# A change to a kernel

A Trainium2 kernel in Tile for eight cores. Each change is traced through the code before it is run; then its result is given, and at the end why.

## The inputs

From the reference program:

~~~python
kernel_name = 'mk_recurrent_d1_jaxref_r4_e20291'
~~~

The reference program's inputs, by name, type and shape, before any split over the cores:

~~~text
L0_attn_x: bfloat16 [4, 2048, 256]
L0_attn_W_in: bfloat16 [256, 264]
L0_attn_b_in: bfloat16 [264]
L0_attn_W_g: bfloat16 [264, 8]
L0_attn_b_g: bfloat16 [8]
L0_attn_W_out: bfloat16 [264, 256]
L0_attn_b_out: bfloat16 [256]
L0_ffn_wg: bfloat16 [32, 256]
L0_ffn_w1: bfloat16 [32, 256, 256]
L0_ffn_w2: bfloat16 [32, 256, 256]
L0_ffn_w3: bfloat16 [32, 256, 256]
L0_ffn_sw1: bfloat16 [256, 256]
L0_ffn_sw2: bfloat16 [256, 256]
L0_ffn_sw3: bfloat16 [256, 256]
~~~

## The kernel

This version passes the check below. Parts that the changes do not touch are left out, as marked.

~~~python
from concourse import mybir
import concourse.bass as bass
from concourse.libnrt import PhysicalAddress, logical_to_physical_core_id
from concourse.replica_groups import get_dma_mask_from_physical
BF = mybir.dt.bfloat16
F16 = mybir.dt.float16
F32 = mybir.dt.float32
U16 = mybir.dt.uint16
U32 = mybir.dt.uint32
I32 = mybir.dt.int32
OP = mybir.AluOpType
AF = mybir.ActivationFunctionType
AX = mybir.AxisListType
NT = 8
E = 32
NG = 4
W = 48
GS = E * W
GC = GS // 128
GP = GS + 16
NBD = 4
NC = NG * GC + 1
DB = NG * GS
CAP = 1280
XD = NG * GP
NW = NG * W
def input_shard_spec():
    return {"L0_attn_x": (("core_a", "core_b"), "hbm", None)}
def kernel(tc, ins, outs):
    nc = tc.nc
    V, S, P, T, SY = nc.vector, nc.scalar, nc.gpsimd, nc.tensor, nc.sync
# ... lines 32 to 35 left out
    with tc.tile_pool(name="c", bufs=1) as cp, \
         tc.tile_pool(name="k", bufs=3) as kp, \
         tc.tile_pool(name="ph", bufs=4, space=bass.MemoryType.PSUM) as php, \
         tc.tile_pool(name="po", bufs=2, space=bass.MemoryType.PSUM) as pop, \
         tc.tile_pool(name="pm", bufs=2, space=bass.MemoryType.PSUM) as pmp:
        def big(name):
            return php.tile([128, 512], F32, name=name, tag="big")
        def mid(name):
            return pmp.tile([128, 512], F32, name=name, tag="mid")
        def c(shape, dt, name):
            return cp.tile(shape, dt, name=name)
        x_sb = c([128, NT, 256], BF, "x_sb")
# ... lines 48 to 50 left out
        S.dma_start(out=wg_sb[:], in_=g("L0_ffn_wg"))
        wpc = tc.tile_pool(name="w", bufs=1)
        wp = wpc.__enter__()
        w13 = wp.tile([128, E, 2, 512], BF, name="w13")
        w2 = wp.tile([128, E, 2, 256], BF, name="w2")
        def load_experts(e0):
            for ee in range(e0, e0 + 4, 2):
                pr = slice(ee, ee + 2)
                SY.dma_start(out=w13[:, pr, :, 0:256], in_=g("L0_ffn_w1")[pr].rearrange("e (k p) h -> p (e k) h", p=128))
                SY.dma_start(out=w13[:, pr, :, 256:512], in_=g("L0_ffn_w3")[pr].rearrange("e (k p) h -> p (e k) h", p=128))
            es = slice(e0, e0 + 4)
            SY.dma_start(out=w2[:, es], in_=g("L0_ffn_w2")[es].rearrange("e (k p) h -> p (e k) h", p=128))
# ... lines 63 to 84 left out
        for e0 in range(4, E, 4):
            load_experts(e0)
        def iota(shape, pattern, dt, name, base=0, cm=0):
            t = c(shape, dt, name)
            P.iota(t[:], pattern, base=base, channel_multiplier=cm, allow_small_or_imprecise_dtypes=True)
            return t
        rp = tc.tile_pool(name="r", bufs=1)
        r = rp.__enter__()
        order = tc.manual_schedule(engines={mybir.EngineType.DVE, mybir.EngineType.PE, mybir.EngineType.Activation, mybir.EngineType.Pool})
        order.__enter__()
        io128 = iota([128, 128], [[1, 128]], F16, "io128")
        pidx = iota([128, 1], [[0, 1]], F32, "pidx", cm=1)
        ident = c([128, 128], BF, "ident")
# ... lines 98 to 110 left out
        onesf = c([128, NG * E], F32, "onesf")
        P.memset(onesf[:], 1.0)
        ovp = c([128, NG * E + 1], F32, "ovp")
        P.memset(ovp[:], 0.0)
        K2 = iota([128, NG, 2, E], [[-GS, NG], [0, 2], [-W, E]], F32, "K2", base=DB - W)
        pay = c([128, 40], F32, "pay")
# ... lines 117 to 120 left out
        ioE = c([128, GC + 1, 32], F16, "ioE")
        P.iota(ioE[:, 0:GC, :], [[128, GC], [GS, NG], [0, 8]], base=0, channel_multiplier=0, allow_small_or_imprecise_dtypes=True)
        P.memset(ioE[:, GC, :], float(DB))
        ioP = iota([128, 128, 8], [[1, 128], [0, 8]], F16, "ioP")
        tokb = iota([128, NT, 4], [[128, NT], [0, 4]], F16, "tokb", cm=1)
        tokl = iota([128, NG, 2, 4], [[0, NG], [128, 2], [0, 4]], F16, "tokl", cm=1)
        g1536 = iota([128, NT, 4], [[GS, NG], [0, 8]], F32, "g1536")
        pi_i = iota([128, 1], [[0, 1]], I32, "pi_i", cm=1)
        io16 = iota([128, 8], [[16, 8]], F16, "io16")
        io_m16 = iota([128, 8, 16], [[0, 8], [1, 16]], F16, "io_m16")
        stx = c([33, 1024], BF, "stx")
        sq = c([128, NT], F32, "sq")
        sqj = kp.tile([128, 512], BF, name="sqj", tag="ash", bufs=2)
        for t in range(NT):
            S.activation(sqj[:, 0:256], x_sb[:, t, :], AF.Square, accum_out=sq[:, t:t + 1])
        wgt = c([128, 3, 2, 33], BF, "wgt")
        V.memset(wgt[:], 0.0)
        V.memset(wgt[:, 0, :, 32:33], 1.0)
        wgf = r.tile([128, 2, 32], F32, name="wgf")
# ... lines 140 to 142 left out
        wgb = r.tile([128, 2, 32], BF, name="wgb")
# ... lines 144 to 152 left out
        xT = c([128, 2, 1024], BF, "xT")
        for h in range(2):
            for k in range(2):
                pt = big("pt")
                ptb = pt[:].bitcast(BF)
                for t in range(4):
                    T.transpose(ptb[:, 128 * t:128 * t + 128], x_sb[:, 4 * h + t, 128 * k:128 * k + 128], ident[:])
                V.tensor_copy(xT[:, k, 512 * h:512 * h + 512], ptb[:, 0:512])
        pm16 = c([128, 1], F32, "pm16")
        pd16 = c([128, 1], F32, "pd16")
        tmpi = c([128, 1], I32, "tmpi")
        V.tensor_scalar(tmpi[:, 0:1], pi_i[:], 15, None, OP.bitwise_and)
        V.tensor_copy(pm16[:], tmpi[:, 0:1])
        V.tensor_tensor(out=pd16[:], in0=pidx[:], in1=pm16[:], op=OP.subtract)
        sel16 = c([128, 128], F16, "sel16")
        V.tensor_scalar(sel16[:], io_m16[:].rearrange("p a b -> p (a b)"), pm16[:], None, OP.is_equal)
        ph1 = c([128, 1, 8], F16, "ph1")
        V.tensor_scalar(ph1[:, 0, :], io16[:], pd16[:], None, OP.is_equal)
        pl = mid("pl")
        lg = c([128, NT, E], F32, "lg")
        m8 = c([128, NT, 8], F32, "m8")
# ... lines 174 to 187 left out
        rstd = c([128, NT], F32, "rstd")
        nmr = c([128, NT], F32, "nmr")
        P.tensor_scalar(ve[:], sq[:], 1.0 / 256, 1e-5, OP.mult, OP.add)
        P.tensor_tensor(out=nmr[:], in0=mean[:], in1=mean[:], op=OP.mult)
        P.tensor_tensor(out=ve[:], in0=ve[:], in1=nmr[:], op=OP.subtract)
        P.tensor_tensor(out=rstd[:], in0=ve[:], in1=mhalf[:], op=OP.pow)
        P.tensor_tensor(out=nmr[:], in0=mean[:], in1=rstd[:], op=OP.mult)
# ... lines 195 to 197 left out
        for t in range(NT):
            if t % 3 == 2:
                P.tensor_scalar(xn[:, t, :], x_sb[:, t, :], rstd[:, t:t + 1], nmr[:, t:t + 1], OP.mult, OP.add)
            else:
                S.activation(xn[:, t, :], x_sb[:, t, :], AF.Identity, bias=nmr[:, t:t + 1], scale=rstd[:, t:t + 1])
        winT = c([128, 2, 256], BF, "winT")
        winT2 = c([8, 256], BF, "winT2")
        pwt = big("pwt")
        for ck in range(2):
# ... lines 207 to 222 left out
        P.memset(e32[:, 32:33], 1.0)
        ei = c([128, NT, 4], BF, "ei")
        V.tensor_copy(ei[:], i8[:, :, 0:4])
        oh = r.tile([128, NT, E, 4], BF, name="oh")
        V.tensor_tensor(out=oh[:], in0=ioek[:].unsqueeze(1).to_broadcast([128, NT, E, 4]),
                        in1=ei[:].unsqueeze(2).to_broadcast([128, NT, E, 4]), op=OP.is_equal)
        M2 = r.tile([128, NT, E, 2], BF, name="M2")
        V.tensor_tensor(out=M2[:], in0=oh[:, :, :, 0:2], in1=oh[:, :, :, 2:4], op=OP.add)
        M = r.tile([128, NT, E], BF, name="M")
        V.tensor_tensor(out=M[:], in0=M2[:, :, :, 0], in1=M2[:, :, :, 1], op=OP.add)
        M4 = M[:].rearrange("p (g t) e -> p g t e", t=2)
        pcnt = mid("pcnt")
        for t in range(2):
            T.matmul(pcnt[:, 0:NG * E], lhsT=ones[:], rhs=M4[:, :, t, :], start=(t == 0), stop=(t == 1))
        def prefix(dst, extra):
            dv = dst[:, 0:256].rearrange("p (g t e) -> p g t e", t=2, e=E)
            T.matmul(dst[:, 0:256], lhsT=tri[:], rhs=M[:].rearrange("p t e -> p (t e)"), start=True, stop=False)
            if extra:
                T.matmul(dst[:, 0:256], lhsT=ones16[:], rhs=baser[:].rearrange("p t e -> p (t e)"), start=False, stop=False)
            T.matmul(dv[:, :, 1, :], lhsT=ones[:], rhs=M4[:, :, 0, :], start=False, stop=True)
            return dv
        posv = prefix(big("pos"), False)
        pos2v = prefix(big("pos2"), True)
        posS = r.tile([128, NG, 2, E], F32, name="posS")
        S.activation(posS[:], posv, AF.Copy, scale=32768.0)
        bc = lambda ap: ap.unsqueeze(2).to_broadcast([128, NG, 2, E])
        cell = c([128, NG, E], F32, "cell")
        V.tensor_copy(cell[:].rearrange("p g e -> p (g e)"), pcnt[:, 0:NG * E])
        V.tensor_reduce(pay[:, 0:E], cell[:].rearrange("p g e -> p e g"), AX.X, OP.add)
        allp = c([128, 8, 40], F32, "allp")
        with tc.collective(replica_groups=[list(range(8))], shared_outs=[allp[:]], sems=1) as cc:
            (recv,) = cc.sems
            cc.remote_dma_broadcast_einops(allp[:], pay[:], remote_sem=recv, repeat="R p f -> S p R f")
            cc.wait_inc(recv, 16, acquire=[allp[:]])
        tab = c([128, 1024, 2], BF, "tab")
        for h in range(2):
            for k in range(2):
                pt = big("pt2")
# ... lines 261 to 290 left out
        SY.dma_start(out=wout2[0:8, :], in_=g("L0_attn_W_out")[256:264, :])
        for h in range(2):
            SY.dma_start(out=x_sb[:, 4 * h:4 * h + 4, :], in_=x[512 * h:512 * h + 512, :].rearrange("(n p) d -> p n d", p=128))
        d4 = r.tile([128, NT, 4], F32, name="d4")
        P.tensor_tensor(out=d4[:], in0=m8[:, :, 0:4], in1=m8[:, :, 0:1].to_broadcast([128, NT, 4]), op=OP.subtract)
        P.tensor_tensor(out=d4[:], in0=d4[:], in1=rstd[:].unsqueeze(2).to_broadcast([128, NT, 4]), op=OP.mult)
        dz = lg
        P.tensor_tensor(out=dz[:], in0=lg[:], in1=m8[:, :, 0:1].to_broadcast([128, NT, E]), op=OP.subtract)
        P.tensor_tensor(out=dz[:], in0=dz[:], in1=rstd[:].unsqueeze(2).to_broadcast([128, NT, E]), op=OP.mult)
        S.activation(d4[:], d4[:], AF.Exp)
        S.activation(dz[:], dz[:], AF.Exp)
        nb = r.tile([128, NG * E], I32, name="nb")
        s1 = r.tile([128, NG, 2, E], F32, name="s1")
        V.tensor_scalar(nb[:], cell[:].rearrange("p g e -> p (g e)"), 31.0 - W, 0.0, OP.add, OP.max)
        V.tensor_scalar(nb[:], nb[:], 0x7E0, None, OP.bitwise_and)
        V.tensor_tensor_scan(ovp[:, 1:], onesf[:], nb[:], 0.0, OP.mult, OP.add)
        D = r.tile([128, NG, 2, E], F32, name="D")
        V.tensor_tensor(out=D[:], in0=K2[:], in1=bc(ovp[:, 0:NG * E].rearrange("p (g e) -> p g e", e=E)), op=OP.add)
        V.scalar_tensor_tensor(s1[:], posv, float(W), D[:], OP.is_ge, OP.mult)
        V.tensor_tensor(out=s1[:], in0=s1[:], in1=pos2v, op=OP.add)
        s1v = s1[:].rearrange("p g t e -> p (g t) e")
        sm = r.tile([128, NT, E, 4], F32, name="sm", tag="sh")
        V.tensor_tensor(out=sm[:], in0=oh[:], in1=s1v.unsqueeze(3).to_broadcast([128, NT, E, 4]), op=OP.mult)
        slot = r.tile([128, NT, 4], I32, name="slot")
        with nc.allow_low_precision(reason="one nonzero term per sum, small integers"):
            V.tensor_reduce(slot[:], sm[:].rearrange("p t e k -> p t k e"), AX.X, OP.add)
        slf = slot[:].rearrange("p a b -> p (a b)")
        pci = r.tile([128, 2, 32], I32, name="pci")
        V.tensor_scalar(pci[:, 0, :], slf, 127, None, OP.bitwise_and)
        V.tensor_scalar(pci[:, 1, :], slf, 0x3F80, None, OP.bitwise_and)
        pc = r.tile([128, 2, 32], F16, name="pc")
        V.tensor_copy(pc[:], pci[:])
        Eb = r.tile([128, GC + 1, 32], F16, name="Eb")
        V.tensor_tensor(out=Eb[:], in0=ioE[:], in1=pc[:, 1, :].unsqueeze(1).to_broadcast([128, GC + 1, 32]), op=OP.is_equal)
        Rt0 = r.tile([128, GC + 1, 32], F16, name="Rt0", tag="sh")
        Rt = r.tile([128, GC + 1, 32], F16, name="Rt")
        V.tensor_tensor(out=Rt0[:, 0:GC], in0=Eb[:, 0:GC], in1=tokl[:].rearrange("p a b c -> p (a b c)").unsqueeze(1).to_broadcast([128, GC, 32]), op=OP.mult)
        V.tensor_tensor(out=Rt0[:, GC], in0=Eb[:, GC], in1=tokb[:].rearrange("p a b -> p (a b)"), op=OP.mult)
        PP = r.tile([128, 4, 128, 8], F16, name="PP")
        for q in range(4):
            V.tensor_tensor(out=PP[:, q], in0=ioP[:], in1=pc[:, 0, 8 * q:8 * q + 8].unsqueeze(1).to_broadcast([128, 128, 8]), op=OP.is_equal)
        gate = c([8, 1024], F32, "gate")
        u = c([8, 1024], BF, "u")
        for h in range(2):
            hs_ = slice(512 * h, 512 * h + 512)
            si = kp.tile([8, 512], BF, name="si", tag="ash", bufs=2)
# ... lines 337 to 343 left out
            S.activation(u[:, hs_], gate[:, hs_], AF.Copy, bias=0.5, scale=-0.5)
            S.activation(gate[:, hs_], gate[:, hs_], AF.Copy, bias=0.5, scale=0.5)
            S.activation(si[:], psi[0:8, :], AF.Identity, bias=bsi[:])
            P.tensor_tensor(out=u[:, hs_], in0=si[:], in1=u[:, hs_], op=OP.mult)
        hs = c([128, 2, 1024], BF, "hs")
        def shared_up(h):
            ts = slice(512 * h, 512 * h + 512)
            for hk in range(2):
                p1 = big("p1")
                p3 = big("p3")
                for k in range(2):
                    T.matmul(p1[:], lhsT=sw13[:, k, 128 * hk:128 * hk + 128], rhs=tab[:, ts, k], start=(k == 0), stop=(k == 1))
                for k in range(2):
                    T.matmul(p3[:], lhsT=sw13[:, k, 256 + 128 * hk:256 + 128 * hk + 128], rhs=tab[:, ts, k], start=(k == 0), stop=(k == 1))
                a = kp.tile([128, 512], BF, name="ash", bufs=2)
                S.activation(a[:], p1[:], AF.Silu)
                if h:
                    V.tensor_tensor(out=hs[:, hk, ts], in0=p3[:], in1=a[:], op=OP.mult)
                else:
                    S.copy(hs[:, hk, ts], p3[:])
                    P.tensor_tensor(out=hs[:, hk, ts], in0=hs[:, hk, ts], in1=a[:], op=OP.mult)
        shared_up(0)
        def lists(dst, rt):
            for q in range(32):
                gq = q // 8
                T.matmul(dst[:, gq * (GC + 1):(gq + 1) * (GC + 1)], lhsT=PP[:, gq, :, q % 8], rhs=rt[:, :, q], start=(q % 8 == 0), stop=(q % 8 == 7))
            return dst[:, 0:NG * (GC + 1)].rearrange("p (g c) -> p g c", c=GC + 1)
        pL = lists(mid("pL"), Rt0)
        T2 = r.tile([128, NC, 8], F16, name="T2")
        V.tensor_tensor(out=T2[:, 0:NC - 1, :].rearrange("p (g c) f -> p g c f", g=NG), in0=pL[:, :, 0:GC].unsqueeze(3).to_broadcast([128, NG, GC, 8]),
                        in1=ph1[:].unsqueeze(1).to_broadcast([128, NG, GC, 8]), op=OP.mult)
        ldyn = c([128, 1], F32, "ldyn")
        V.tensor_reduce(ldyn[:], pL[:, :, GC], AX.X, OP.add)
        V.tensor_scalar(T2[:, NC - 1, :], ph1[:, 0, :], ldyn[:], None, OP.mult)
        pI = mid("pI")
        T.matmul(pI[:, 0:NC * 8], lhsT=sel16[:], rhs=T2[:].rearrange("p a b -> p (a b)"), start=True, stop=True)
        idx = c([128, NC * 8 + 16], U16, "idx")
        P.memset(idx[:, NC * 8:], 0)
        V.tensor_copy(idx[:, 0:NC * 8], pI[:, 0:NC * 8])
        P.memset(stx[:], 0.0)
        P.memset(stx[32:33, :], 1.0)
        xe = c([128, XD + 144, 2], BF, "xe")
        tabu = tab[:].rearrange("p n k -> p (n k)").bitcast(U32).rearrange("p (n k) -> p n k", k=1)
        xeu = xe[:].rearrange("p n k -> p (n k)").bitcast(U32).rearrange("p (n k) -> p n k", k=1)
        for h in range(2):
            for gg in range(NG):
                o, n = h * GS // 2, GS // 2
                P.indirect_copy(xeu[:, gg * GP + o:gg * GP + o + n, :], tabu[:, 256 * gg:256 * gg + 256, :], idx[:, (gg * GS + o) // 16:(gg * GS + o + n) // 16], True)
        P.indirect_copy(xeu[:, XD:XD + 132, :], tabu, idx[:, DB // 16:DB // 16 + 9], True)
        xev = xe[:, 0:XD, :].rearrange("p (g n) k -> p g n k", g=NG)
        P.memset(xev[:, :, GS:, :], 0.0)
        shared_up(1)
        den = r.tile([128, NT], F32, name="den")
        Z = r.tile([128, NT], F32, name="Z")
        V.tensor_reduce(den[:], d4[:], AX.X, OP.add)
        V.tensor_reduce(Z[:], dz[:], AX.X, OP.add)
        V.scalar_tensor_tensor(den[:], Z[:], 1e-9, den[:], OP.mult, OP.add)
        V.reciprocal(den[:], den[:])
        w4 = r.tile([128, NT, 4], F16, name="w4")
        V.tensor_tensor(out=w4[:], in0=d4[:], in1=den[:].unsqueeze(2).to_broadcast([128, NT, 4]), op=OP.mult)
        V.tensor_tensor(out=Rt[:], in0=Eb[:], in1=w4[:].rearrange("p a b -> p (a b)").unsqueeze(1).to_broadcast([128, GC + 1, 32]), op=OP.mult)
        pW = lists(mid("pW"), Rt)
        wL = c([128, NG, GC], F16, "wL")
        V.tensor_copy(wL[:], pW[:, :, 0:GC])
        wdyn = c([128, 1], F32, "wdyn")
        V.tensor_reduce(wdyn[:], pW[:, :, GC], AX.X, OP.add)
        ltm = c([128, 8, 8], F32, "ltm")
        V.tensor_scalar(ltm[:], dlt[:], 0.0, None, OP.is_gt)
        prm = c([128, 8, 8], F32, "prm")
        V.tensor_scalar(prm[:], dlt[:], 1.0, None, OP.is_equal)
        V.tensor_tensor(out=prm[:], in0=prm[:], in1=odd[:].rearrange("p a b c -> p (a b) c"), op=OP.mult)
        msk = c([128, 2, 8], F32, "msk")
        V.tensor_copy(msk[:, 0:1, :], ltm[:, bass.ds(pid, 1), :])
        V.tensor_copy(msk[:, 1:2, :], prm[:, bass.ds(pid, 1), :])
        eo = r.tile([1, NBD, NG * E], F32, name="eo")
        V.tensor_tensor(out=eo[:], in0=jr[:].unsqueeze(2).to_broadcast([1, NBD, NG * E]),
                        in1=ovp[0:1, 1:].unsqueeze(1).to_broadcast([1, NBD, NG * E]), op=OP.is_ge)
        ef = r.tile([1, NBD], F32, name="ef")
        V.tensor_reduce(ef[:], eo[:], AX.X, OP.add)
        efi = r.tile([1, NBD], I32, name="efi")
        V.tensor_scalar(efi[:], ef[:], float(NG * E - 1), None, OP.min)
        eid = c([1, NBD], I32, "eid")
        V.tensor_scalar(eid[:], efi[:], E - 1, None, OP.bitwise_and)
        sc1 = r.tile([8, 1024], F32, name="sc1", tag="sh")
        V.tensor_tensor_scan(sc1[:], gate[:], u[:], 0.0, OP.mult, OP.add)
        V.tensor_copy(pay[0:8, 32:33], sc1[:, 1023:1024])
        pay2 = c([8, 16], F32, "pay2")
        alls = c([8, 8, 16], F32, "alls")
        V.memset(pay2[:], 0.0)
# ... lines 433 to 438 left out
        V.tensor_tensor(out=ini8[:], in0=alls[:, :, 0], in1=msk[0:8, 1, :], op=OP.mult)
        ini = c([8, 1], F32, "ini")
        V.tensor_reduce(ini[:], ini8[:], AX.X, OP.add)
        sc2 = r.tile([8, 1024], F32, name="sc2", tag="sh")
        for h in range(4):
            hs_ = slice(256 * h, 256 * h + 256)
            V.tensor_tensor_scan(sc2[:, hs_], gate[:, hs_], u[:, hs_], ini[:] if h == 0 else sc2[:, 256 * h - 1:256 * h], OP.mult, OP.add)
        S.copy(stx[0:8, :], sc2[:])
        pfx3 = r.tile([128, E, 8], F32, name="pfx3")
        V.tensor_tensor(out=pfx3[:], in0=allp[:, :, 0:E].rearrange("p r e -> p e r"), in1=msk[:, 0:1, :].to_broadcast([128, E, 8]), op=OP.mult)
        pfx = c([128, E], F32, "pfx")
        V.tensor_reduce(pfx[:], pfx3[:], AX.X, OP.add)
        pfg = r.tile([128, NG, E], F32, name="pfg")
        P.tensor_scalar(pfg[:, 0, :], pfx[:], 32768.0, -32768.0 * (CAP - 1), OP.mult, OP.add)
        P.tensor_scalar(cell[:], cell[:], 32768.0, None, OP.mult)
        for gg in range(1, NG):
            P.tensor_tensor(out=pfg[:, gg, :], in0=pfg[:, gg - 1, :], in1=cell[:, gg - 1, :], op=OP.add)
        P.tensor_tensor(out=posS[:], in0=posS[:], in1=bc(pfg[:]), op=OP.add)
        P.tensor_scalar(posS[:], posS[:], 0.0, None, OP.max)
        P.tensor_tensor(out=posS[:], in0=posS[:], in1=s1[:], op=OP.add)
        sm2 = r.tile([128, NT, E, 4], F32, name="sm2", tag="sh")
        P.tensor_tensor(out=sm2[:], in0=oh[:], in1=posS[:].rearrange("p g t e -> p (g t) e").unsqueeze(3).to_broadcast([128, NT, E, 4]), op=OP.mult)
        gs = r.tile([128, NT, 4], F32, name="gs")
        V.tensor_reduce(gs[:], sm2[:].rearrange("p t e k -> p t k e"), AX.X, OP.add)
        V.tensor_tensor(out=gs[:], in0=gs[:], in1=g1536[:], op=OP.subtract)
        gf = r.tile([128, 32], F16, name="gf")
        V.tensor_scalar(gf[:], gs[:].rearrange("p a b -> p (a b)"), float(GS), None, OP.min)
        T3 = r.tile([128, 32, 8], F16, name="T3")
        V.tensor_tensor(out=T3[:], in0=gf[:].unsqueeze(2).to_broadcast([128, 32, 8]), in1=ph1[:].to_broadcast([128, 32, 8]), op=OP.mult)
        pJ = mid("pJ")
        T.matmul(pJ[:, 0:256], lhsT=sel16[:], rhs=T3[:].rearrange("p a b -> p (a b)"), start=True, stop=True)
        gidx = c([128, 256], U16, "gidx")
        V.tensor_copy(gidx[:], pJ[:, 0:256])
        pK = mid("pK")
        for gg in range(NG):
            T.matmul(pK[0:1, 4 * gg:4 * gg + 4], lhsT=gf[:, 8 * gg + 7:8 * gg + 8], rhs=ident16[:, 124:128], start=True, stop=True)
        gl = c([1, 16], I32, "gl")
        V.tensor_copy(gl[:], pK[0:1, 0:16])
        order.__exit__(None, None, None)
        rp.__exit__(None, None, None)
        opc = tc.tile_pool(name="o", bufs=1, reuse_waits="tile")
        o_ = opc.__enter__()
        wbc = o_.tile([128, NG, GS], F16, name="wbc")
        accx = o_.tile([128, NT, 256], BF, name="accx")
        P.memset(accx[:], 0.0)
        s_sb = xT[:].rearrange("p a b -> p (a b)").rearrange("p (t d) -> p t d", d=256)
        def attn_out(t):
            ps = mid("ps")
            tsl = slice(128 * t, 128 * t + 128)
            for k in range(2):
                T.matmul(ps[:, 0:256], lhsT=tab[:, tsl, k], rhs=wc[:, k, :], start=(k == 0), stop=False)
            T.matmul(ps[:, 0:256], lhsT=stx[:, tsl], rhs=wout2[:], start=False, stop=True)
            S.copy(s_sb[:, t, :], ps[:, 0:256])
        hTd = o_.tile([128, NBD, 2, 128], BF, name="hTd")
        V.memset(hTd[:], 0.0)
        ydyn = o_.tile([128, 256], BF, name="ydyn")
        Ow = o_.tile([128, NT, 128], BF, name="Ow")
        io1024 = o_.tile([128, 1024], F16, name="io1024")
        P.iota(io1024[:], [[1, 1024]], base=0, channel_multiplier=0, allow_small_or_imprecise_dtypes=True)
        V.tensor_scalar(Ow[:].rearrange("p a b -> p (a b)"), io1024[:], ldyn[:], None, OP.is_equal)
        def act_mul(p1, p3, n, o):
            a = kp.tile([128, 2 * NW], BF, name="a")
            S.activation(a[:, 0:n], p1[:, 0:n], AF.Silu)
            return a
        def up(e):
            p1, p3 = big("p1"), big("p3")
            for m, pp in ((0, p1), (1, p3)):
                for hk in range(2):
                    o = m * 256 + hk * 128
                    for k in range(2):
                        T.matmul(pp[:, NW * hk:NW * hk + NW], lhsT=w13[:, e, k, o:o + 128], rhs=xev[:, :, W * e:W * e + W, k], start=(k == 0), stop=(k == 1))
            hT = kp.tile([128, 2, NW], BF, name="hT")
            a = kp.tile([128, 2 * NW], BF, name="a")
            S.activation(a[:], p1[:, 0:2 * NW], AF.Silu)
            V.tensor_tensor(out=hT[:].rearrange("p a b -> p (a b)"), in0=p3[:, 0:2 * NW], in1=a[:], op=OP.mult)
            return hT
        def weights(cc):
            for gg in range(NG):
                pw = mid("pw")
                for i in range(4):
                    T.matmul(pw[:, 128 * i:128 * i + 128], lhsT=wL[:, gg, 4 * cc + i:4 * cc + i + 1].to_broadcast([128, 128]), rhs=ident16[:], start=True, stop=True)
                S.copy(wbc[:, gg, 512 * cc:512 * cc + 512], pw[:])
        def down(e, hT):
            po = pop.tile([128, 512], F32, name="po")
            for dk in range(2):
                for hk in range(2):
                    T.matmul(po[:, NW * dk:NW * dk + NW], lhsT=w2[:, e, hk, 128 * dk:128 * dk + 128], rhs=hT[:, hk, :], start=(hk == 0), stop=(hk == 1))
            y1 = kp.tile([128, NW], F32, name="y1")
            S.copy(y1[:], po[:, NW:2 * NW])
            for eng, dk, src in ((V, 0, po[:, 0:NW]), (P, 1, y1[:])):
                eng.tensor_tensor(out=xev[:, :, W * e:W * e + W, dk], in0=src.rearrange("p (g n) -> p g n", g=NG),
                                  in1=wbc[:, :, W * e:W * e + W], op=OP.mult)
        def dyn_up():
# ... lines 532 to 540 left out
            a = kp.tile([128, 2 * NW], BF, name="a")
# ... lines 542 to 546 left out
        def dyn_down(regs):
            po = pop.tile([128, 512], F32, name="po")
            for b in range(NBD):
                for hk in range(2):
                    T.matmul(po[:, 0:256], lhsT=hTd[:, b, hk, :], rhs=w2[:, bass.ds(regs[b], 1), hk, :],
                             start=(b == 0 and hk == 0), stop=(b == NBD - 1 and hk == 1))
            S.activation(ydyn[:], po[:, 0:256], AF.Copy, scale=wdyn[:])
# ... lines 554 to 564 left out
        for t in range(NT):
            attn_out(t)
        opc.__exit__(None, None, None)
        wpc.__exit__(None, None, None)
        epc = tc.tile_pool(name="ev", bufs=1, reuse_waits="tile")
        ep = epc.__enter__()
        every = ep.tile([128, NT, 8, 256], BF, name="every")
        mine = ep.tile([128, NT, 256], BF, name="mine")
        G = [ep.tile([128, 1024, 2], BF, name=f"G{gg}") for gg in range(NG)]
        for t in range(NT):
# ... lines 575 to 581 left out
            g2 = ep.tile([128, 2, 128, 2], BF, name="g2", bufs=3)
            gv = G[gg][:, 512 * t2:512 * t2 + 512, :].rearrange("p (k n) d -> p k n d", k=4)
            V.tensor_tensor(out=g2[:], in0=gv[:, 0:2], in1=gv[:, 2:4], op=OP.add)
            acc = pop.tile([128, 512], F32, name="acc", tag="po")
            tsl = slice(128 * t, 128 * t + 128)
            for hk in range(2):
                T.matmul(acc[:, 0:256], lhsT=hs[:, hk, tsl], rhs=sw2[:, hk, :], start=(hk == 0), stop=False)
            T.matmul(acc[:, 0:256], lhsT=ident[:], rhs=accx[:, t, :], start=False, stop=False)
            T.matmul(acc[:, 0:256], lhsT=Ow[:, t, :], rhs=ydyn[:], start=False, stop=False)
            for k in range(2):
                for d in range(2):
                    T.matmul(acc[:, 128 * d:128 * d + 128], lhsT=g2[:, k, :, d], rhs=ident[:], start=False, stop=(k == 1 and d == 1))
            gt = kp.tile([128, 256], BF, name="gt")
            S.activation(gt[:], acc[:, 0:256], AF.Silu)
# ... lines 596 to 598 left out
        NCH = 4
        TC = NT // NCH
# ... lines 601 to 625 left out
~~~

## The check

Each version is built for the chip and then run in the instruction-level simulator with its race detector on. The run must end, and the outputs must be finite and agree with the reference within bounds. A version can fail by a data race, a semaphore race, a deadlock, NaN or inf, wrong values, a read of memory that it has not written, or a refusal by the build. The simulator fills memory that was never written with NaN and refuses most reads of bytes that still belong to an earlier tile. Tile gives a tile its slot at its first write; tiles of one tag take their slots in the order in which the code first writes them, while other ready work may be reordered; a deadlock over slots is found when the kernel is built. The race detector takes semaphore waits and drains, with what follows from them, as order. Queue order serves between TensorE's matmuls and transposes, except in the row-tile case below; on another engine it does not order a compute instruction's write after an earlier compute instruction's read, whatever the distance. It also counts as data races, when nothing orders them, two engines on one PSUM bank and 32-partition quadrant, reads included; two matmuls from different row tiles of one tiling mode into one bank and quadrant; and two Pool instructions in which different Q7 cores both read or both write the same 16 partitions, the cores being counted from each operand's start partition. A wait on an engine's compute instruction covers its earlier compute instructions. Most reads of SBUF or PSUM bytes last written under another tensor's name are refused, padding included.

## Change 1, to the kernel above

~~~diff
--- before.py
+++ after.py
@@ -88,6 +88,8 @@
             t = c(shape, dt, name)
             P.iota(t[:], pattern, base=base, channel_multiplier=cm, allow_small_or_imprecise_dtypes=True)
             return t
+        rp1 = tc.tile_pool(name="r1", bufs=1)
+        r1 = rp1.__enter__()
         rp = tc.tile_pool(name="r", bufs=1)
         r = rp.__enter__()
         order = tc.manual_schedule(engines={mybir.EngineType.DVE, mybir.EngineType.PE, mybir.EngineType.Activation, mybir.EngineType.Pool})
@@ -124,15 +126,12 @@
         ioP = iota([128, 128, 8], [[1, 128], [0, 8]], F16, "ioP")
         tokb = iota([128, NT, 4], [[128, NT], [0, 4]], F16, "tokb", cm=1)
         tokl = iota([128, NG, 2, 4], [[0, NG], [128, 2], [0, 4]], F16, "tokl", cm=1)
+        t128 = iota([128, NT], [[128, NT]], F32, "t128")
         g1536 = iota([128, NT, 4], [[GS, NG], [0, 8]], F32, "g1536")
         pi_i = iota([128, 1], [[0, 1]], I32, "pi_i", cm=1)
         io16 = iota([128, 8], [[16, 8]], F16, "io16")
         io_m16 = iota([128, 8, 16], [[0, 8], [1, 16]], F16, "io_m16")
         stx = c([33, 1024], BF, "stx")
-        sq = c([128, NT], F32, "sq")
-        sqj = kp.tile([128, 512], BF, name="sqj", tag="ash", bufs=2)
-        for t in range(NT):
-            S.activation(sqj[:, 0:256], x_sb[:, t, :], AF.Square, accum_out=sq[:, t:t + 1])
         wgt = c([128, 3, 2, 33], BF, "wgt")
         V.memset(wgt[:], 0.0)
         V.memset(wgt[:, 0, :, 32:33], 1.0)
@@ -157,7 +156,11 @@
                 ptb = pt[:].bitcast(BF)
                 for t in range(4):
                     T.transpose(ptb[:, 128 * t:128 * t + 128], x_sb[:, 4 * h + t, 128 * k:128 * k + 128], ident[:])
-                V.tensor_copy(xT[:, k, 512 * h:512 * h + 512], ptb[:, 0:512])
+                (S.copy if k else V.tensor_copy)(xT[:, k, 512 * h:512 * h + 512], ptb[:, 0:512])
+        sq = c([128, NT], F32, "sq")
+        sqj = kp.tile([128, 512], BF, name="sqj", tag="ash", bufs=2)
+        for t in range(NT):
+            S.activation(sqj[:, 0:256], x_sb[:, t, :], AF.Square, accum_out=sq[:, t:t + 1])
         pm16 = c([128, 1], F32, "pm16")
         pd16 = c([128, 1], F32, "pd16")
         tmpi = c([128, 1], I32, "tmpi")
@@ -200,6 +203,14 @@
                 P.tensor_scalar(xn[:, t, :], x_sb[:, t, :], rstd[:, t:t + 1], nmr[:, t:t + 1], OP.mult, OP.add)
             else:
                 S.activation(xn[:, t, :], x_sb[:, t, :], AF.Identity, bias=nmr[:, t:t + 1], scale=rstd[:, t:t + 1])
+        d4 = r.tile([128, NT, 4], F32, name="d4")
+        P.tensor_tensor(out=d4[:], in0=m8[:, :, 0:4], in1=m8[:, :, 0:1].to_broadcast([128, NT, 4]), op=OP.subtract)
+        P.tensor_tensor(out=d4[:], in0=d4[:], in1=rstd[:].unsqueeze(2).to_broadcast([128, NT, 4]), op=OP.mult)
+        dz = lg
+        P.tensor_tensor(out=dz[:], in0=lg[:], in1=m8[:, :, 0:1].to_broadcast([128, NT, E]), op=OP.subtract)
+        P.tensor_tensor(out=dz[:], in0=dz[:], in1=rstd[:].unsqueeze(2).to_broadcast([128, NT, E]), op=OP.mult)
+        S.activation(d4[:], d4[:], AF.Exp)
+        S.activation(dz[:], dz[:], AF.Exp)
         winT = c([128, 2, 256], BF, "winT")
         winT2 = c([8, 256], BF, "winT2")
         pwt = big("pwt")
@@ -223,7 +234,7 @@
         P.memset(e32[:, 32:33], 1.0)
         ei = c([128, NT, 4], BF, "ei")
         V.tensor_copy(ei[:], i8[:, :, 0:4])
-        oh = r.tile([128, NT, E, 4], BF, name="oh")
+        oh = r1.tile([128, NT, E, 4], BF, name="oh")
         V.tensor_tensor(out=oh[:], in0=ioek[:].unsqueeze(1).to_broadcast([128, NT, E, 4]),
                         in1=ei[:].unsqueeze(2).to_broadcast([128, NT, E, 4]), op=OP.is_equal)
         M2 = r.tile([128, NT, E, 2], BF, name="M2")
@@ -243,8 +254,6 @@
             return dv
         posv = prefix(big("pos"), False)
         pos2v = prefix(big("pos2"), True)
-        posS = r.tile([128, NG, 2, E], F32, name="posS")
-        S.activation(posS[:], posv, AF.Copy, scale=32768.0)
         bc = lambda ap: ap.unsqueeze(2).to_broadcast([128, NG, 2, E])
         cell = c([128, NG, E], F32, "cell")
         V.tensor_copy(cell[:].rearrange("p g e -> p (g e)"), pcnt[:, 0:NG * E])
@@ -254,6 +263,36 @@
             (recv,) = cc.sems
             cc.remote_dma_broadcast_einops(allp[:], pay[:], remote_sem=recv, repeat="R p f -> S p R f")
             cc.wait_inc(recv, 16, acquire=[allp[:]])
+        nb = r.tile([128, NG * E], I32, name="nb")
+        s1 = r1.tile([128, NG, 2, E], F32, name="s1")
+        V.tensor_scalar(nb[:], cell[:].rearrange("p g e -> p (g e)"), 31.0 - W, 0.0, OP.add, OP.max)
+        V.tensor_scalar(nb[:], nb[:], 0x7E0, None, OP.bitwise_and)
+        V.tensor_tensor_scan(ovp[:, 1:], onesf[:], nb[:], 0.0, OP.mult, OP.add)
+        D = r.tile([128, NG, 2, E], F32, name="D")
+        V.tensor_tensor(out=D[:], in0=K2[:], in1=bc(ovp[:, 0:NG * E].rearrange("p (g e) -> p g e", e=E)), op=OP.add)
+        V.scalar_tensor_tensor(s1[:], posv, float(W), D[:], OP.is_ge, OP.mult)
+        V.tensor_tensor(out=s1[:], in0=s1[:], in1=pos2v, op=OP.add)
+        s1v = s1[:].rearrange("p g t e -> p (g t) e")
+        sm = r1.tile([128, NT, E, 4], F32, name="sm", tag="sh")
+        V.tensor_tensor(out=sm[:], in0=oh[:], in1=s1v.unsqueeze(3).to_broadcast([128, NT, E, 4]), op=OP.mult)
+        slot = r.tile([128, NT, 4], I32, name="slot")
+        with nc.allow_low_precision(reason="one nonzero term per sum, small integers"):
+            V.tensor_reduce(slot[:], sm[:].rearrange("p t e k -> p t k e"), AX.X, OP.add)
+        slf = slot[:].rearrange("p a b -> p (a b)")
+        pci = r.tile([128, 2, 32], I32, name="pci")
+        V.tensor_scalar(pci[:, 0, :], slf, 127, None, OP.bitwise_and)
+        V.tensor_scalar(pci[:, 1, :], slf, 0x3F80, None, OP.bitwise_and)
+        pc = r.tile([128, 2, 32], F16, name="pc")
+        V.tensor_copy(pc[:], pci[:])
+        Eb = r.tile([128, GC + 1, 32], F16, name="Eb")
+        V.tensor_tensor(out=Eb[:], in0=ioE[:], in1=pc[:, 1, :].unsqueeze(1).to_broadcast([128, GC + 1, 32]), op=OP.is_equal)
+        Rt0 = r1.tile([128, GC + 1, 32], F16, name="Rt0", tag="sh")
+        Rt = r.tile([128, GC + 1, 32], F16, name="Rt")
+        V.tensor_tensor(out=Rt0[:, 0:GC], in0=Eb[:, 0:GC], in1=tokl[:].rearrange("p a b c -> p (a b c)").unsqueeze(1).to_broadcast([128, GC, 32]), op=OP.mult)
+        V.tensor_tensor(out=Rt0[:, GC], in0=Eb[:, GC], in1=tokb[:].rearrange("p a b -> p (a b)"), op=OP.mult)
+        PP = r.tile([128, 4, 128, 8], F16, name="PP")
+        for q in range(4):
+            V.tensor_tensor(out=PP[:, q], in0=ioP[:], in1=pc[:, 0, 8 * q:8 * q + 8].unsqueeze(1).to_broadcast([128, 128, 8]), op=OP.is_equal)
         tab = c([128, 1024, 2], BF, "tab")
         for h in range(2):
             for k in range(2):
@@ -291,45 +330,12 @@
         SY.dma_start(out=wout2[0:8, :], in_=g("L0_attn_W_out")[256:264, :])
         for h in range(2):
             SY.dma_start(out=x_sb[:, 4 * h:4 * h + 4, :], in_=x[512 * h:512 * h + 512, :].rearrange("(n p) d -> p n d", p=128))
-        d4 = r.tile([128, NT, 4], F32, name="d4")
-        P.tensor_tensor(out=d4[:], in0=m8[:, :, 0:4], in1=m8[:, :, 0:1].to_broadcast([128, NT, 4]), op=OP.subtract)
-        P.tensor_tensor(out=d4[:], in0=d4[:], in1=rstd[:].unsqueeze(2).to_broadcast([128, NT, 4]), op=OP.mult)
-        dz = lg
-        P.tensor_tensor(out=dz[:], in0=lg[:], in1=m8[:, :, 0:1].to_broadcast([128, NT, E]), op=OP.subtract)
-        P.tensor_tensor(out=dz[:], in0=dz[:], in1=rstd[:].unsqueeze(2).to_broadcast([128, NT, E]), op=OP.mult)
-        S.activation(d4[:], d4[:], AF.Exp)
-        S.activation(dz[:], dz[:], AF.Exp)
-        nb = r.tile([128, NG * E], I32, name="nb")
-        s1 = r.tile([128, NG, 2, E], F32, name="s1")
-        V.tensor_scalar(nb[:], cell[:].rearrange("p g e -> p (g e)"), 31.0 - W, 0.0, OP.add, OP.max)
-        V.tensor_scalar(nb[:], nb[:], 0x7E0, None, OP.bitwise_and)
-        V.tensor_tensor_scan(ovp[:, 1:], onesf[:], nb[:], 0.0, OP.mult, OP.add)
-        D = r.tile([128, NG, 2, E], F32, name="D")
-        V.tensor_tensor(out=D[:], in0=K2[:], in1=bc(ovp[:, 0:NG * E].rearrange("p (g e) -> p g e", e=E)), op=OP.add)
-        V.scalar_tensor_tensor(s1[:], posv, float(W), D[:], OP.is_ge, OP.mult)
-        V.tensor_tensor(out=s1[:], in0=s1[:], in1=pos2v, op=OP.add)
-        s1v = s1[:].rearrange("p g t e -> p (g t) e")
-        sm = r.tile([128, NT, E, 4], F32, name="sm", tag="sh")
-        V.tensor_tensor(out=sm[:], in0=oh[:], in1=s1v.unsqueeze(3).to_broadcast([128, NT, E, 4]), op=OP.mult)
-        slot = r.tile([128, NT, 4], I32, name="slot")
-        with nc.allow_low_precision(reason="one nonzero term per sum, small integers"):
-            V.tensor_reduce(slot[:], sm[:].rearrange("p t e k -> p t k e"), AX.X, OP.add)
-        slf = slot[:].rearrange("p a b -> p (a b)")
-        pci = r.tile([128, 2, 32], I32, name="pci")
-        V.tensor_scalar(pci[:, 0, :], slf, 127, None, OP.bitwise_and)
-        V.tensor_scalar(pci[:, 1, :], slf, 0x3F80, None, OP.bitwise_and)
-        pc = r.tile([128, 2, 32], F16, name="pc")
-        V.tensor_copy(pc[:], pci[:])
-        Eb = r.tile([128, GC + 1, 32], F16, name="Eb")
-        V.tensor_tensor(out=Eb[:], in0=ioE[:], in1=pc[:, 1, :].unsqueeze(1).to_broadcast([128, GC + 1, 32]), op=OP.is_equal)
-        Rt0 = r.tile([128, GC + 1, 32], F16, name="Rt0", tag="sh")
-        Rt = r.tile([128, GC + 1, 32], F16, name="Rt")
-        V.tensor_tensor(out=Rt0[:, 0:GC], in0=Eb[:, 0:GC], in1=tokl[:].rearrange("p a b c -> p (a b c)").unsqueeze(1).to_broadcast([128, GC, 32]), op=OP.mult)
-        V.tensor_tensor(out=Rt0[:, GC], in0=Eb[:, GC], in1=tokb[:].rearrange("p a b -> p (a b)"), op=OP.mult)
-        PP = r.tile([128, 4, 128, 8], F16, name="PP")
-        for q in range(4):
-            V.tensor_tensor(out=PP[:, q], in0=ioP[:], in1=pc[:, 0, 8 * q:8 * q + 8].unsqueeze(1).to_broadcast([128, 128, 8]), op=OP.is_equal)
-        gate = c([8, 1024], F32, "gate")
+        posS = r1.tile([128, NG, 2, E], F32, name="posS")
+        S.activation(posS[:], posv, AF.Copy, scale=32768.0)
+        P.memset(stx[:], 0.0)
+        P.memset(stx[32:33, :], 1.0)
+        gate_f = c([128, 1024], F32, "gate")
+        gate = gate_f[0:8, :]
         u = c([8, 1024], BF, "u")
         for h in range(2):
             hs_ = slice(512 * h, 512 * h + 512)
@@ -345,6 +351,33 @@
             S.activation(gate[:, hs_], gate[:, hs_], AF.Copy, bias=0.5, scale=0.5)
             S.activation(si[:], psi[0:8, :], AF.Identity, bias=bsi[:])
             P.tensor_tensor(out=u[:, hs_], in0=si[:], in1=u[:, hs_], op=OP.mult)
+        def lists(dst, rt):
+            for q in range(32):
+                gq = q // 8
+                T.matmul(dst[:, gq * (GC + 1):(gq + 1) * (GC + 1)], lhsT=PP[:, gq, :, q % 8], rhs=rt[:, :, q], start=(q % 8 == 0), stop=(q % 8 == 7))
+            return dst[:, 0:NG * (GC + 1)].rearrange("p (g c) -> p g c", c=GC + 1)
+        pL = lists(mid("pL"), Rt0)
+        T2 = r.tile([128, NC, 8], F16, name="T2")
+        V.tensor_tensor(out=T2[:, 0:NC - 1, :].rearrange("p (g c) f -> p g c f", g=NG), in0=pL[:, :, 0:GC].unsqueeze(3).to_broadcast([128, NG, GC, 8]),
+                        in1=ph1[:].unsqueeze(1).to_broadcast([128, NG, GC, 8]), op=OP.mult)
+        ldyn = c([128, 1], F32, "ldyn")
+        V.tensor_reduce(ldyn[:], pL[:, :, GC], AX.X, OP.add)
+        V.tensor_scalar(T2[:, NC - 1, :], ph1[:, 0, :], ldyn[:], None, OP.mult)
+        pI = mid("pI")
+        T.matmul(pI[:, 0:NC * 8], lhsT=sel16[:], rhs=T2[:].rearrange("p a b -> p (a b)"), start=True, stop=True)
+        idx = c([128, NC * 8 + 16], U16, "idx")
+        P.memset(idx[:, NC * 8:], 0)
+        V.tensor_copy(idx[:, 0:NC * 8], pI[:, 0:NC * 8])
+        xe = c([128, XD + 144, 2], BF, "xe")
+        tabu = tab[:].rearrange("p n k -> p (n k)").bitcast(U32).rearrange("p (n k) -> p n k", k=1)
+        xeu = xe[:].rearrange("p n k -> p (n k)").bitcast(U32).rearrange("p (n k) -> p n k", k=1)
+        for h in range(4):
+            for gg in range(NG):
+                o, n = h * GS // 4, GS // 4
+                P.indirect_copy(xeu[:, gg * GP + o:gg * GP + o + n, :], tabu[:, 256 * gg:256 * gg + 256, :], idx[:, (gg * GS + o) // 16:(gg * GS + o + n) // 16], True)
+        P.indirect_copy(xeu[:, XD:XD + 132, :], tabu, idx[:, DB // 16:DB // 16 + 9], True)
+        xev = xe[:, 0:XD, :].rearrange("p (g n) k -> p g n k", g=NG)
+        P.memset(xev[:, :, GS:, :], 0.0)
         hs = c([128, 2, 1024], BF, "hs")
         def shared_up(h):
             ts = slice(512 * h, 512 * h + 512)
@@ -363,36 +396,6 @@
                     S.copy(hs[:, hk, ts], p3[:])
                     P.tensor_tensor(out=hs[:, hk, ts], in0=hs[:, hk, ts], in1=a[:], op=OP.mult)
         shared_up(0)
-        def lists(dst, rt):
-            for q in range(32):
-                gq = q // 8
-                T.matmul(dst[:, gq * (GC + 1):(gq + 1) * (GC + 1)], lhsT=PP[:, gq, :, q % 8], rhs=rt[:, :, q], start=(q % 8 == 0), stop=(q % 8 == 7))
-            return dst[:, 0:NG * (GC + 1)].rearrange("p (g c) -> p g c", c=GC + 1)
-        pL = lists(mid("pL"), Rt0)
-        T2 = r.tile([128, NC, 8], F16, name="T2")
-        V.tensor_tensor(out=T2[:, 0:NC - 1, :].rearrange("p (g c) f -> p g c f", g=NG), in0=pL[:, :, 0:GC].unsqueeze(3).to_broadcast([128, NG, GC, 8]),
-                        in1=ph1[:].unsqueeze(1).to_broadcast([128, NG, GC, 8]), op=OP.mult)
-        ldyn = c([128, 1], F32, "ldyn")
-        V.tensor_reduce(ldyn[:], pL[:, :, GC], AX.X, OP.add)
-        V.tensor_scalar(T2[:, NC - 1, :], ph1[:, 0, :], ldyn[:], None, OP.mult)
-        pI = mid("pI")
-        T.matmul(pI[:, 0:NC * 8], lhsT=sel16[:], rhs=T2[:].rearrange("p a b -> p (a b)"), start=True, stop=True)
-        idx = c([128, NC * 8 + 16], U16, "idx")
-        P.memset(idx[:, NC * 8:], 0)
-        V.tensor_copy(idx[:, 0:NC * 8], pI[:, 0:NC * 8])
-        P.memset(stx[:], 0.0)
-        P.memset(stx[32:33, :], 1.0)
-        xe = c([128, XD + 144, 2], BF, "xe")
-        tabu = tab[:].rearrange("p n k -> p (n k)").bitcast(U32).rearrange("p (n k) -> p n k", k=1)
-        xeu = xe[:].rearrange("p n k -> p (n k)").bitcast(U32).rearrange("p (n k) -> p n k", k=1)
-        for h in range(2):
-            for gg in range(NG):
-                o, n = h * GS // 2, GS // 2
-                P.indirect_copy(xeu[:, gg * GP + o:gg * GP + o + n, :], tabu[:, 256 * gg:256 * gg + 256, :], idx[:, (gg * GS + o) // 16:(gg * GS + o + n) // 16], True)
-        P.indirect_copy(xeu[:, XD:XD + 132, :], tabu, idx[:, DB // 16:DB // 16 + 9], True)
-        xev = xe[:, 0:XD, :].rearrange("p (g n) k -> p g n k", g=NG)
-        P.memset(xev[:, :, GS:, :], 0.0)
-        shared_up(1)
         den = r.tile([128, NT], F32, name="den")
         Z = r.tile([128, NT], F32, name="Z")
         V.tensor_reduce(den[:], d4[:], AX.X, OP.add)
@@ -407,6 +410,9 @@
         V.tensor_copy(wL[:], pW[:, :, 0:GC])
         wdyn = c([128, 1], F32, "wdyn")
         V.tensor_reduce(wdyn[:], pW[:, :, GC], AX.X, OP.add)
+        order.__exit__(None, None, None)
+        rp.__exit__(None, None, None)
+        shared_up(1)
         ltm = c([128, 8, 8], F32, "ltm")
         V.tensor_scalar(ltm[:], dlt[:], 0.0, None, OP.is_gt)
         prm = c([128, 8, 8], F32, "prm")
@@ -415,18 +421,17 @@
         msk = c([128, 2, 8], F32, "msk")
         V.tensor_copy(msk[:, 0:1, :], ltm[:, bass.ds(pid, 1), :])
         V.tensor_copy(msk[:, 1:2, :], prm[:, bass.ds(pid, 1), :])
-        eo = r.tile([1, NBD, NG * E], F32, name="eo")
+        eo = r1.tile([1, NBD, NG * E], F32, name="eo")
         V.tensor_tensor(out=eo[:], in0=jr[:].unsqueeze(2).to_broadcast([1, NBD, NG * E]),
                         in1=ovp[0:1, 1:].unsqueeze(1).to_broadcast([1, NBD, NG * E]), op=OP.is_ge)
-        ef = r.tile([1, NBD], F32, name="ef")
+        ef = r1.tile([1, NBD], F32, name="ef")
         V.tensor_reduce(ef[:], eo[:], AX.X, OP.add)
-        efi = r.tile([1, NBD], I32, name="efi")
+        efi = r1.tile([1, NBD], I32, name="efi")
         V.tensor_scalar(efi[:], ef[:], float(NG * E - 1), None, OP.min)
         eid = c([1, NBD], I32, "eid")
         V.tensor_scalar(eid[:], efi[:], E - 1, None, OP.bitwise_and)
-        sc1 = r.tile([8, 1024], F32, name="sc1", tag="sh")
-        V.tensor_tensor_scan(sc1[:], gate[:], u[:], 0.0, OP.mult, OP.add)
-        V.tensor_copy(pay[0:8, 32:33], sc1[:, 1023:1024])
+        sc1 = r1.tile([8, 1024], F32, name="sc1", tag="sh")
+        V.tensor_tensor_scan(sc1[:], gate, u[:], 0.0, OP.mult, OP.add)
         pay2 = c([8, 16], F32, "pay2")
         alls = c([8, 8, 16], F32, "alls")
         V.memset(pay2[:], 0.0)
@@ -439,16 +444,16 @@
         V.tensor_tensor(out=ini8[:], in0=alls[:, :, 0], in1=msk[0:8, 1, :], op=OP.mult)
         ini = c([8, 1], F32, "ini")
         V.tensor_reduce(ini[:], ini8[:], AX.X, OP.add)
-        sc2 = r.tile([8, 1024], F32, name="sc2", tag="sh")
+        sc2 = r1.tile([8, 1024], F32, name="sc2", tag="sh")
         for h in range(4):
             hs_ = slice(256 * h, 256 * h + 256)
             V.tensor_tensor_scan(sc2[:, hs_], gate[:, hs_], u[:, hs_], ini[:] if h == 0 else sc2[:, 256 * h - 1:256 * h], OP.mult, OP.add)
         S.copy(stx[0:8, :], sc2[:])
-        pfx3 = r.tile([128, E, 8], F32, name="pfx3")
+        pfx3 = r1.tile([128, E, 8], F32, name="pfx3")
         V.tensor_tensor(out=pfx3[:], in0=allp[:, :, 0:E].rearrange("p r e -> p e r"), in1=msk[:, 0:1, :].to_broadcast([128, E, 8]), op=OP.mult)
         pfx = c([128, E], F32, "pfx")
         V.tensor_reduce(pfx[:], pfx3[:], AX.X, OP.add)
-        pfg = r.tile([128, NG, E], F32, name="pfg")
+        pfg = r1.tile([128, NG, E], F32, name="pfg")
         P.tensor_scalar(pfg[:, 0, :], pfx[:], 32768.0, -32768.0 * (CAP - 1), OP.mult, OP.add)
         P.tensor_scalar(cell[:], cell[:], 32768.0, None, OP.mult)
         for gg in range(1, NG):
@@ -456,14 +461,14 @@
         P.tensor_tensor(out=posS[:], in0=posS[:], in1=bc(pfg[:]), op=OP.add)
         P.tensor_scalar(posS[:], posS[:], 0.0, None, OP.max)
         P.tensor_tensor(out=posS[:], in0=posS[:], in1=s1[:], op=OP.add)
-        sm2 = r.tile([128, NT, E, 4], F32, name="sm2", tag="sh")
+        sm2 = r1.tile([128, NT, E, 4], F32, name="sm2", tag="sh")
         P.tensor_tensor(out=sm2[:], in0=oh[:], in1=posS[:].rearrange("p g t e -> p (g t) e").unsqueeze(3).to_broadcast([128, NT, E, 4]), op=OP.mult)
-        gs = r.tile([128, NT, 4], F32, name="gs")
+        gs = r1.tile([128, NT, 4], F32, name="gs")
         V.tensor_reduce(gs[:], sm2[:].rearrange("p t e k -> p t k e"), AX.X, OP.add)
         V.tensor_tensor(out=gs[:], in0=gs[:], in1=g1536[:], op=OP.subtract)
-        gf = r.tile([128, 32], F16, name="gf")
+        gf = r1.tile([128, 32], F16, name="gf")
         V.tensor_scalar(gf[:], gs[:].rearrange("p a b -> p (a b)"), float(GS), None, OP.min)
-        T3 = r.tile([128, 32, 8], F16, name="T3")
+        T3 = r1.tile([128, 32, 8], F16, name="T3")
         V.tensor_tensor(out=T3[:], in0=gf[:].unsqueeze(2).to_broadcast([128, 32, 8]), in1=ph1[:].to_broadcast([128, 32, 8]), op=OP.mult)
         pJ = mid("pJ")
         T.matmul(pJ[:, 0:256], lhsT=sel16[:], rhs=T3[:].rearrange("p a b -> p (a b)"), start=True, stop=True)
@@ -474,13 +479,11 @@
             T.matmul(pK[0:1, 4 * gg:4 * gg + 4], lhsT=gf[:, 8 * gg + 7:8 * gg + 8], rhs=ident16[:, 124:128], start=True, stop=True)
         gl = c([1, 16], I32, "gl")
         V.tensor_copy(gl[:], pK[0:1, 0:16])
-        order.__exit__(None, None, None)
-        rp.__exit__(None, None, None)
         opc = tc.tile_pool(name="o", bufs=1, reuse_waits="tile")
         o_ = opc.__enter__()
         wbc = o_.tile([128, NG, GS], F16, name="wbc")
-        accx = o_.tile([128, NT, 256], BF, name="accx")
-        P.memset(accx[:], 0.0)
+        accx = gate_f[:].bitcast(BF).rearrange("p (t d) -> p t d", d=256)
+        P.memset(gate_f[:], 0.0)
         s_sb = xT[:].rearrange("p a b -> p (a b)").rearrange("p (t d) -> p t d", d=256)
         def attn_out(t):
             ps = mid("ps")
@@ -492,10 +495,8 @@
         hTd = o_.tile([128, NBD, 2, 128], BF, name="hTd")
         V.memset(hTd[:], 0.0)
         ydyn = o_.tile([128, 256], BF, name="ydyn")
-        Ow = o_.tile([128, NT, 128], BF, name="Ow")
-        io1024 = o_.tile([128, 1024], F16, name="io1024")
-        P.iota(io1024[:], [[1, 1024]], base=0, channel_multiplier=0, allow_small_or_imprecise_dtypes=True)
-        V.tensor_scalar(Ow[:].rearrange("p a b -> p (a b)"), io1024[:], ldyn[:], None, OP.is_equal)
+        ld8 = o_.tile([128, NT], F32, name="ld8")
+        V.tensor_scalar(ld8[:], t128[:], ldyn[:], -1.0, OP.subtract, OP.mult)
         def act_mul(p1, p3, n, o):
             a = kp.tile([128, 2 * NW], BF, name="a")
             S.activation(a[:, 0:n], p1[:, 0:n], AF.Silu)
@@ -523,7 +524,7 @@
             for dk in range(2):
                 for hk in range(2):
                     T.matmul(po[:, NW * dk:NW * dk + NW], lhsT=w2[:, e, hk, 128 * dk:128 * dk + 128], rhs=hT[:, hk, :], start=(hk == 0), stop=(hk == 1))
-            y1 = kp.tile([128, NW], F32, name="y1")
+            y1 = o_.tile([128, NW], F32, name="y1", bufs=4)
             S.copy(y1[:], po[:, NW:2 * NW])
             for eng, dk, src in ((V, 0, po[:, 0:NW]), (P, 1, y1[:])):
                 eng.tensor_tensor(out=xev[:, :, W * e:W * e + W, dk], in0=src.rearrange("p (g n) -> p g n", g=NG),
@@ -565,6 +566,7 @@
         for t in range(NT):
             attn_out(t)
         opc.__exit__(None, None, None)
+        rp1.__exit__(None, None, None)
         wpc.__exit__(None, None, None)
         epc = tc.tile_pool(name="ev", bufs=1, reuse_waits="tile")
         ep = epc.__enter__()
@@ -582,12 +584,14 @@
             g2 = ep.tile([128, 2, 128, 2], BF, name="g2", bufs=3)
             gv = G[gg][:, 512 * t2:512 * t2 + 512, :].rearrange("p (k n) d -> p k n d", k=4)
             V.tensor_tensor(out=g2[:], in0=gv[:, 0:2], in1=gv[:, 2:4], op=OP.add)
+            Ow = ep.tile([128, 128], BF, name="Ow", bufs=3)
+            V.tensor_scalar(Ow[:], io128[:], ld8[:, t:t + 1], None, OP.is_equal)
             acc = pop.tile([128, 512], F32, name="acc", tag="po")
             tsl = slice(128 * t, 128 * t + 128)
             for hk in range(2):
                 T.matmul(acc[:, 0:256], lhsT=hs[:, hk, tsl], rhs=sw2[:, hk, :], start=(hk == 0), stop=False)
             T.matmul(acc[:, 0:256], lhsT=ident[:], rhs=accx[:, t, :], start=False, stop=False)
-            T.matmul(acc[:, 0:256], lhsT=Ow[:, t, :], rhs=ydyn[:], start=False, stop=False)
+            T.matmul(acc[:, 0:256], lhsT=Ow[:], rhs=ydyn[:], start=False, stop=False)
             for k in range(2):
                 for d in range(2):
                     T.matmul(acc[:, 128 * d:128 * d + 128], lhsT=g2[:, k, :, d], rhs=ident[:], start=False, stop=(k == 1 and d == 1))
~~~

### Trace

1. The hunks, in order.
   - Pool `r1` opens below `r`.
   - `t128`, F32 [128,8], is added, and the `sq`/`sqj` block (tag `ash`) moves behind the `xT` loop.
   - The `xT` evacuation uses S for k=1 and V for k=0.
   - `d4`/`dz` moves up behind `xn`; `oh` goes to `r1`.
   - `posS` moves down into `r1`; the `nb` to `PP` chain moves up behind the first broadcast.
   - The `stx` memsets move up, and `gate_f` becomes [128,1024] with `gate = gate_f[0:8, :]`.
   - `lists`, `pL`, `pI`, `idx` and the gathers move ahead of `shared_up(0)`; the gathers go from halves to quarters.
   - The manual schedule and `r` end after `wdyn`, with `shared_up(1)` behind them; later `r` tiles become `r1` tiles.
   - The copy of `sc1` into `pay` is removed.
   - `accx` becomes a view of `gate_f`; `ld8` replaces the full `Ow` and `io1024`; `y1` goes to `o_` with four buffers.
   - `r1` closes after `o`, and `Ow` is built per token tile in `ev`.

2. Pool nesting. The opens are w, r1, r and the closes r; then o opens; the closes are o, r1, w. This is last in, first out. New `r1` tiles such as `eo` appear while `r` is already closed, as `c` tiles appear over an open `w`; addresses are assigned later, when scheduled. Which `r` tiles are still read after `rp.__exit__`? Printed candidates are `PP`, `Eb`, `Rt`, `T2`, `d4`, `den`, `Z` and `w4`; the last reads are the `pW` matmuls and the `Rt` product, both before the exit. `oh`, `s1` and `posS` are read later by `sm2` and `posS`, and all three are in `r1`. `ini8` is allocated in left-out lines, so its pool cannot be judged.

3. `dz = lg` overwrites the logits in place. Could an earlier reader now come after it? `m8` and `i8` are filled in left-out lines, which stand ahead of the first `d4` line. The only printed readers of `lg` are the `dz` lines. `i8` is first read at `ei`; where it is made is not printed. `rstd` is written just above on P and read there. `S.activation(d4[:], d4[:], AF.Exp)` follows the P writes through Tile's dependency. The later reads are `den` and `Z`, unchanged in content.

4. `sq` and `xT`. `sq` is first read at `P.tensor_scalar(ve[:], sq[:], ...)`, still later than its new place. `x_sb` is reloaded by the later SY DMA, whose write Tile orders behind the S reads. On S the k=1 copy waits for PE transposes of its own `big` tile; each tile is one bank with a single reader, V or S. The Trainium skill's PSUM page says ScalarE may read any dtype from PSUM, so the bf16 view is legal, and the destination is SBUF.

5. PSUM slots. `pos` and `pos2` are written, then `pt2` four times. Formerly `s1` came after `pt2` in the code. Now V reads `pos` at `D`'s compare and `pos2` at the add before any `pt2` copy; `posS` on S still holds `pos` until after the table loop. So at most the same two of four slots are held. Can V block? Its `s1` needs `pos2` (PE, issued earlier), `K2` and `ovp` (P, earlier). No producer is later in code. V and S reading the `pos` bank are serialised by Tile's bank dependency.

6. `mid` and `ash`. `mid` goes pcnt, pL, pI, pW, then pJ, pK. PE runs `pL` after `Rt0` and `PP` (V), then `pI` after `T2` (V, reads pL), then `shared_up(0)`, then `pW`. V copies `idx` from pI before it makes `Rt`. No circle. `ash` is first written as sqj, si, si, then `a` four times. P reads the first two `a` tiles behind the gathers; those gathers wait for `idx`, which waits for nothing in `shared_up`. `shared_up(1)` has its first `a` wait for that P read.

7. Tag `sh`, one slot in `r1`: sm, Rt0, sc1, sc2, sm2. First writers are V, V, V, V, P, in code order. Rt0's last reader is the `pL` matmul at q=31; sc2's is `S.copy(stx[0:8, :], ...)`. Each release depends only on earlier code, so leaving the manual schedule before sc1 makes no cycle.

8. Gathers. GS=1536, so n=384. At h=0, gg=0: output 0:384, index columns 0:24. At h=1, gg=2: output 2·1552+384=3488 to 3872, index columns (3072+384)/16=216 to 240. At h=3, gg=3: output 4656+1152=5808 to 6192, columns 360:384. Coverage is exact, XD is 6208, and the dynamic gather starts at column 384. The writes are disjoint and every operand starts at partition 0, so the cores keep their own partitions. `tab` is finished in code before them.

9. `stx`. The two memsets both write row 32, from different Pool cores (start 0 against start 32). Does anything order them? The bytes overlap, so Tile's write-after-write tracking applies, and Tile owns all semaphores. The pair is still adjacent; no instruction came between. `S.copy` into rows 0:8 comes later and is a tracked write.

10. `gate_f` and `accx`. 1024 F32 is 4096 bytes; as BF it is 2048 elements, 8 by 256. `P.memset(gate_f[:], 0.0)` writes all 128 partitions under the same tensor before any printed `accx` read. The last `gate` readers, the `sc2` scans on V, are earlier accessors of the same tile, so the memset waits. Partitions 8 to 127 are not read before it in the printed lines.

11. `ld8`. The value is (128t − ldyn)·(−1) = ldyn − 128t. `io128` holds 0..127, so `Ow[p,n]` is 1 where ldyn = 128t+n, as the old table. For t=0, ldyn=5 gives column 5; t=3, ldyn=400 gives column 16; t=7, ldyn=1023 gives 127. All are exact. The pointer scalar and the immediate are F32, and both tensors are in SBUF.
    Is `ld8` stale, since `opc` has closed? Its writes and reads keep the tensor name. The `ev` tiles are opened after `w` closes, in w's room of 65536+32768=98304 bytes. The printed `ev` tiles are 32768+4096+16384+3072+768=57088 bytes, so they need not reach the region above, where `ydyn` is also still read. Left-out `ev` tiles cannot be added.

12. Space. Moving tiles from `r` to `r1` keeps their sum. `o` loses `accx` 4096, `Ow` 2048 and `io1024` 2048, and gains `y1` 3072 and `ld8` 32, so it is about 18 KiB with `wbc`. It now shares only the remaining `r` room, itself roughly 15 KiB in printed tiles. `kp` gives back 2304. Growth is small.

13. The removed `pay` copy. The broadcast of `pay` precedes it in code and no printed line reads `pay[0:8, 32:33]` later. How `pay2` gets its value is left out, so that cannot be decided.

14. Weighing. No printed line gives a race, a cycle, a stale read or an illegal operand. The riskiest new access is the read of `ld8` after its pool closes; it is closed by `ev` taking w's room below it. The remaining doubt sits in left-out lines around `pay2`, `ini8` and `i8`. The forecast is that the version passes.

Verdict before the run: it passes the check (chance of passing: 80 in 100).

### Result

The version passed the check.

## Why change 1 passed

A near version read memory that it had not written, or went out of bounds:

~~~text
concourse.bass_interp.WorkerFailure: Worker process crashed during simulation: 1 (exit code 1), 2 (exit code 1), 3 (exit code 1), 4 (exit code 1), 5 (exit code 1), 6 (exit code 1), 7 (exit code 1), 8 (exit code 1)
Worker 1 raised RuntimeError: Attempt to read data for sbuf tensor gate_538 (id: 93) accessed memory that's partially uninitialized
(The other workers' errors are in this exception's `raised`, and on stderr.)
~~~

From that version to this one:

~~~diff
--- before.py
+++ after.py
@@ -484,4 +484,5 @@
         wbc = o_.tile([128, NG, GS], F16, name="wbc")
         accx = gate_f[:].bitcast(BF).rearrange("p (t d) -> p t d", d=256)
+        P.memset(gate_f[:], 0.0)
         s_sb = xT[:].rearrange("p a b -> p (a b)").rearrange("p (t d) -> p t d", d=256)
         def attn_out(t):
~~~

The place that could most easily have broken is the new storage of `accx`. It is now a view of `gate_f`, a [128, 1024] F32 tile. All printed writes before the memset go through `gate = gate_f[0:8, :]`, so they reach partitions 0 to 7 only. Yet `T.matmul(acc[:, 0:256], lhsT=ident[:], rhs=accx[:, t, :], ...)` reads all 128 partitions.

`P.memset(gate_f[:], 0.0)` keeps this right. It fills all 4096 bytes per partition, which is 8 × 256 BF elements. It touches the same tile as the earlier `gate` scans, so Tile orders it after the last of them, those that produce `sc2`.

The near version differs by that one line, and its message names `gate_538` as "partially uninitialized". That fits partitions 8 to 127, which nothing printed had written. The message does not name the reader. Likely it is this matmul or an access to `accx` in left-out lines. Unless left-out lines overwrite them, partitions 0 to 7 would also have carried old `gate` values into the sum (not run).

In the kernel before the change, `accx` was its own tile with `P.memset(accx[:], 0.0)`. The deciding rule, that most reads of never-written bytes are refused, comes from the check's statement and the message.

On a chip. No chip run of this version is shown, and a pass in the simulator leaves that open.

The trace in hindsight. Step 10 decided it: it sets the eight written partitions against the full memset and orders that memset after the `sc2` scans. Step 14 ranks the read of `ld8` as the riskiest; the near version's run points to step 10's memset instead.

Step 3 is false in "The later reads are `den` and `Z`": the `w4` product also reads `d4`. It is later in V's code and tracked, so nothing follows. Step 6's order for `mid` is incomplete: `pl` takes a slot ahead of `pcnt`, and `pw` and `ps` are of the same tag. The change leaves `pl` in its place ahead of `pcnt`, so nothing follows from this either.

Steps 2, 3, 11, 12 and 13 leave points open on left-out lines (`ini8`, `i8`, further `ev` and `r` tiles, `pay2`). The pass settles these for the simulator.

To carry over. When an accumulator is moved into a tile that was written on a few partitions only, check that a write covers every partition and byte of the new view before its first read, and that this write comes after the old contents' last reader.
